# Layer 1: new timetable for the next group's back-transposes and SiLU batches in the last band, with the waits that follow from it

A Trainium2 kernel in raw Bass, reviewed for correctness before it was run.

## The reference

~~~python
import numpy as np
import jax
import jax.numpy as jnp
def _softmax(x, axis=-1):
    return jax.nn.softmax(x, axis=axis)
def _gelu(x):
    return jax.nn.gelu(x, approximate=True)
def _silu(x):
    return jax.nn.silu(x)
def _sigmoid(x):
    return jax.nn.sigmoid(x)
def _layernorm(x, axis=-1, eps=1e-5):
    m = jnp.mean(x, axis=axis, keepdims=True)
    v = jnp.var(x, axis=axis, keepdims=True)
    return (x - m) / jnp.sqrt(v + eps)
def _scatter_add(tgt, idx, src, axis=0):
    return tgt.at[idx].add(src)
def _segment_sum(src, seg, n):
    return jax.ops.segment_sum(src, seg, n)
kernel_name = 'mk_conv_seq_d2_conv_nchw96_679cf8'
def setup_inputs(seed: int = 0):
    np.random.seed(seed)
    _w = jnp.asarray
    def _rec_inputs():
        import jax
        import jax.numpy as jnp
        _gk = jax.random.key(seed)
        x = 7.572e-06 + 1 * jax.random.normal(jax.random.fold_in(_gk, 1), (32, 96, 56, 56), jnp.float32)
        return x
    x = _rec_inputs()
    def _L0_conv_setup():
        import jax, jax.numpy as jnp
        import numpy as np
        LN_EPS = 1e-05
        key = jax.random.key(seed)
        ks = jax.random.split(key, 8)
        dim, B, H, W = (96, 32, 56, 56)
        return {'x': jax.random.normal(ks[0], (B, dim, H, W), jnp.float32), 'conv_w': jax.random.normal(ks[1], (dim, 1, 7, 7), jnp.float32) * 0.05, 'conv_b': jax.random.normal(ks[2], (dim,), jnp.float32) * 0.05, 'ln_g': jnp.ones((dim,), jnp.float32), 'ln_b': jnp.zeros((dim,), jnp.float32), 'w1': jax.random.normal(ks[3], (dim, 4 * dim), jnp.float32) * 0.05, 'b1': jax.random.normal(ks[4], (4 * dim,), jnp.float32) * 0.05, 'w2': jax.random.normal(ks[5], (4 * dim, dim), jnp.float32) * 0.05, 'b2': jax.random.normal(ks[6], (dim,), jnp.float32) * 0.05, 'layer_scale': jnp.ones((dim, 1, 1), jnp.float32)}
    _L0_conv_all = _L0_conv_setup()
    _L0_conv_in = {k: v for k, v in _L0_conv_all.items() if k in ('conv_w', 'conv_b', 'ln_g', 'ln_b', 'w1', 'b1', 'w2', 'b2', 'layer_scale', )}
    del _L0_conv_all
    def _L1_conv_setup():
        import jax, jax.numpy as jnp
        import numpy as np
        B_SZ, D, H, W = (32, 96, 64, 64)
        N = 4
        R = 6
        K = 5
        EPS = 1e-09
        LOG_EPS = float(np.log(EPS))
        def _forward(x, conv_w, conv_b, x_proj_w, dt_w, dt_b, A_logs, Ds):
            B, C, h, w = x.shape
            L = h * w
            x = jax.lax.conv_general_dilated(x, conv_w, window_strides=(1, 1), padding=((K // 2, K // 2), (K // 2, K // 2)), dimension_numbers=('NCHW', 'OIHW', 'NCHW'), feature_group_count=C)
            x = x + conv_b[None, :, None, None]
            x = jax.nn.silu(x)
            xs = x.reshape(B, C, L)
            x_dbl = jnp.einsum('kd,bdl->bkl', x_proj_w, xs)
            dts, Bs, Cs = (x_dbl[:, :R], x_dbl[:, R:R + N], x_dbl[:, R + N:])
            delta = jax.nn.softplus(jnp.einsum('dr,brl->bdl', dt_w, dts) + dt_b[None, :, None])
            A = -jnp.exp(A_logs)
            log_dA = jnp.maximum(delta[:, :, None, :] * A[None, :, :, None], LOG_EPS)
            P = jnp.exp(jnp.cumsum(log_dA, axis=-1))
            dB_u = delta[:, :, None, :] * Bs[:, None, :, :] * xs[:, :, None, :]
            hs = P * jnp.cumsum(dB_u / jnp.maximum(P, EPS), axis=-1)
            y = jnp.einsum('bdnl,bnl->bdl', hs, Cs) + xs * Ds[None, :, None]
            return y.reshape(B, C, h, w)
        key = jax.random.key(seed)
        ks = jax.random.split(key, 8)
        x = jax.random.normal(ks[0], (B_SZ, D, H, W), dtype=jnp.float32)
        conv_w = jax.random.normal(ks[1], (D, 1, K, K), dtype=jnp.float32) * (1.0 / K)
        conv_b = jax.random.normal(ks[2], (D,), dtype=jnp.float32) * 0.02
        x_proj_w = jax.random.normal(ks[3], (R + 2 * N, D), dtype=jnp.float32) * D ** (-0.5)
        dt_w = jax.random.uniform(ks[4], (D, R), dtype=jnp.float32, minval=-R ** (-0.5), maxval=R ** (-0.5))
        dt = jnp.exp(jax.random.uniform(ks[5], (D,), dtype=jnp.float32) * (np.log(0.1) - np.log(0.001)) + np.log(0.001))
        dt = jnp.clip(dt, 0.0001, None)
        dt_b = dt + jnp.log(-jnp.expm1(-dt))
        A_logs = jnp.log(jnp.broadcast_to(jnp.arange(1, N + 1, dtype=jnp.float32), (D, N)))
        Ds = jnp.ones((D,), dtype=jnp.float32)
        return {'x': x, 'conv_w': conv_w, 'conv_b': conv_b, 'x_proj_w': x_proj_w, 'dt_w': dt_w, 'dt_b': dt_b, 'A_logs': A_logs, 'Ds': Ds}
    _L1_conv_all = _L1_conv_setup()
    _L1_conv_in = {k: v for k, v in _L1_conv_all.items() if k in ('conv_w', 'conv_b', 'x_proj_w', 'dt_w', 'dt_b', 'A_logs', 'Ds', )}
    del _L1_conv_all
    return {
        "x": x,
        "L0_conv_conv_w": _L0_conv_in["conv_w"],
        "L0_conv_conv_b": _L0_conv_in["conv_b"],
        "L0_conv_ln_g": _L0_conv_in["ln_g"],
        "L0_conv_ln_b": _L0_conv_in["ln_b"],
        "L0_conv_w1": _L0_conv_in["w1"],
        "L0_conv_b1": _L0_conv_in["b1"],
        "L0_conv_w2": _L0_conv_in["w2"],
        "L0_conv_b2": _L0_conv_in["b2"],
        "L0_conv_layer_scale": _L0_conv_in["layer_scale"],
        "L1_conv_conv_w": _L1_conv_in["conv_w"],
        "L1_conv_conv_b": _L1_conv_in["conv_b"],
        "L1_conv_x_proj_w": _L1_conv_in["x_proj_w"],
        "L1_conv_dt_w": _L1_conv_in["dt_w"],
        "L1_conv_dt_b": _L1_conv_in["dt_b"],
        "L1_conv_A_logs": _L1_conv_in["A_logs"],
        "L1_conv_Ds": _L1_conv_in["Ds"],
    }
def reference(x, L0_conv_conv_w, L0_conv_conv_b, L0_conv_ln_g, L0_conv_ln_b, L0_conv_w1, L0_conv_b1, L0_conv_w2, L0_conv_b2, L0_conv_layer_scale, L1_conv_conv_w, L1_conv_conv_b, L1_conv_x_proj_w, L1_conv_dt_w, L1_conv_dt_b, L1_conv_A_logs, L1_conv_Ds):
    import jax
    import jax.numpy as jnp
    def _L0_conv_ref(x, conv_w, conv_b, ln_g, ln_b, w1, b1, w2, b2, layer_scale):
        import jax, jax.numpy as jnp
        import numpy as np
        LN_EPS = 1e-05
        dim = x.shape[1]
        h = jax.lax.conv_general_dilated(x, conv_w, window_strides=(1, 1), padding=((3, 3), (3, 3)), dimension_numbers=('NCHW', 'OIHW', 'NCHW'), feature_group_count=dim)
        h = h + conv_b[None, :, None, None]
        h = jnp.transpose(h, (0, 2, 3, 1))
        mu = jnp.mean(h, axis=-1, keepdims=True)
        var = jnp.var(h, axis=-1, keepdims=True)
        h = (h - mu) * jax.lax.rsqrt(var + LN_EPS) * ln_g + ln_b
        h = jax.nn.gelu(jnp.einsum('bhwc,cf->bhwf', h, w1) + b1, approximate=False)
        h = jnp.einsum('bhwf,fc->bhwc', h, w2) + b2
        h = jnp.transpose(h, (0, 3, 1, 2)) * layer_scale[None]
        return h + x
    def _L1_conv_ref(x, conv_w, conv_b, x_proj_w, dt_w, dt_b, A_logs, Ds):
        import jax, jax.numpy as jnp
        import numpy as np
        B_SZ, D, H, W = (32, 96, 64, 64)
        N = 4
        R = 6
        K = 5
        EPS = 1e-09
        LOG_EPS = float(np.log(EPS))
        def _forward(x, conv_w, conv_b, x_proj_w, dt_w, dt_b, A_logs, Ds):
            B, C, h, w = x.shape
            L = h * w
            x = jax.lax.conv_general_dilated(x, conv_w, window_strides=(1, 1), padding=((K // 2, K // 2), (K // 2, K // 2)), dimension_numbers=('NCHW', 'OIHW', 'NCHW'), feature_group_count=C)
            x = x + conv_b[None, :, None, None]
            x = jax.nn.silu(x)
            xs = x.reshape(B, C, L)
            x_dbl = jnp.einsum('kd,bdl->bkl', x_proj_w, xs)
            dts, Bs, Cs = (x_dbl[:, :R], x_dbl[:, R:R + N], x_dbl[:, R + N:])
            delta = jax.nn.softplus(jnp.einsum('dr,brl->bdl', dt_w, dts) + dt_b[None, :, None])
            A = -jnp.exp(A_logs)
            log_dA = jnp.maximum(delta[:, :, None, :] * A[None, :, :, None], LOG_EPS)
            P = jnp.exp(jnp.cumsum(log_dA, axis=-1))
            dB_u = delta[:, :, None, :] * Bs[:, None, :, :] * xs[:, :, None, :]
            hs = P * jnp.cumsum(dB_u / jnp.maximum(P, EPS), axis=-1)
            y = jnp.einsum('bdnl,bnl->bdl', hs, Cs) + xs * Ds[None, :, None]
            return y.reshape(B, C, h, w)
        return _forward(x, conv_w, conv_b, x_proj_w, dt_w, dt_b, A_logs, Ds)
    def _gn(v, G=32, eps=1e-5):
        B_, C_, H_, W_ = v.shape
        g = v.reshape(B_, G, C_ // G, H_, W_)
        m = jnp.mean(g, axis=(2, 3, 4), keepdims=True)
        s = jnp.var(g, axis=(2, 3, 4), keepdims=True)
        return ((g - m) / jnp.sqrt(s + eps)).reshape(v.shape)
    def _ln_c(v, eps=1e-6):
        m = jnp.mean(v, axis=1, keepdims=True)
        s = jnp.var(v, axis=1, keepdims=True)
        return (v - m) / jnp.sqrt(s + eps)
    def _ln_t(v, eps=1e-5):
        m = jnp.mean(v, axis=-1, keepdims=True)
        s = jnp.var(v, axis=-1, keepdims=True)
        return (v - m) / jnp.sqrt(s + eps)
    def _to_tokens(v):
        B_, C_, H_, W_ = v.shape
        return v.reshape(B_, C_, H_ * W_).transpose(0, 2, 1)
    def _from_tokens(t, like):
        B_, C_, H_, W_ = like.shape
        return t.transpose(0, 2, 1).reshape(B_, C_, H_, W_)
    x = _L0_conv_ref(x, L0_conv_conv_w, L0_conv_conv_b, L0_conv_ln_g, L0_conv_ln_b, L0_conv_w1, L0_conv_b1, L0_conv_w2, L0_conv_b2, L0_conv_layer_scale)
    x = _L1_conv_ref(x, L1_conv_conv_w, L1_conv_conv_b, L1_conv_x_proj_w, L1_conv_dt_w, L1_conv_dt_b, L1_conv_A_logs, L1_conv_Ds)
    return x
_drawn_inputs = setup_inputs
def setup_inputs(seed=0):
    import zlib
    import numpy as np
    out = dict(_drawn_inputs(seed))
    spreads = {'L0_conv_ln_g': (1.0, 0.2),
     'L0_conv_ln_b': (0.0, 0.3),
     'L0_conv_layer_scale': (1.0, 0.2),
     'L1_conv_Ds': (1.0, 0.2)}
    factors = {'L1_conv_conv_b': 2.892, 'L1_conv_dt_w': 4.693}
    for name, (base, spread) in spreads.items():
        noise = np.random.default_rng([zlib.crc32(name.encode()), seed]).standard_normal(out[name].shape)
        drawn = base * np.exp(spread * noise) if base else spread * noise
        out[name] = jnp.asarray(drawn.astype(out[name].dtype))
    for name, factor in factors.items():
        out[name] = (out[name] * factor).astype(out[name].dtype)
    return out
~~~

## The kernel before

This version passed the check below.

Parts that the change does not touch are left out, as marked.

~~~python
from contextlib import ExitStack
import numpy as np
import concourse.bass as bass
from concourse import mybir
F32 = mybir.dt.float32
F32R = mybir.dt.float32r
ALU = mybir.AluOpType
ACT = mybir.ActivationFunctionType
AX_X = mybir.AxisListType.X
ds = bass.ds
IMAGES, C, H, W = 32, 96, 56, 56
L = H * W
GI = 4
GROUPS = IMAGES // GI
ROWS = 2
TOK = ROWS * W
IMG_BLK = H // ROWS
BLOCKS = GI * IMG_BLK
BLKS = 4
BT = BLKS * TOK
BANDS = L // BT
UNITS = GI * BANDS
BANK = 512
CQ = 4
QUNITS = C // CQ
TW = 4
# ... lines 27 to 33 left out
FF = 4 * C
FT = FF // 128
FS = 2
LN_EPS = 1e-5
CHUNK = 7
CHUNKS = BLOCKS // CHUNK
# ... lines 40 to 44 left out
CB = 32
CBS = C // CB
# ... lines 47 to 49 left out
HALVES = 2
SLABS = 3
AHEAD = 5
ZSTEPS = 4
U_SLOTS = 4
U_AHEAD = U_SLOTS - 1
B_AHEAD = U_AHEAD + 1
DA_SLOTS = 4
N, R = 4, 6
EPS = 1e-9
TILES = GI * C // 128
STEPS = TILES * N
XB = 32
DT0 = 4 * GI
XD = N * XB
assert GI == N and DT0 + 2 * R <= XB
def window_copy(win, ps_stage, n):
    i, part = n // TURNS1, n % TURNS1
# ... lines 68 to 70 left out
def layer0(nc, groups, x, t1, consts, x1):
    xrow = x.rearrange("b c h w -> (b c) (h w)")
    ximg = x.rearrange("b c h w -> (b c) h w")
    with ExitStack() as ctx:
        def sb(name, shape, dt=F32):
            return ctx.enter_context(nc.sbuf_tensor(name, shape, dt))
        def pb(name):
            return ctx.enter_context(nc.psum_tensor(name, [128, BANK], F32))
        def sem(name):
            return ctx.enter_context(nc.semaphore(name))
# ... lines 81 to 162 left out
        BORDERS = 4
        TURNS = GI * TURNS1
        TURN = {BANDS * (i - 1) + 3 + k: i * TURNS1 + 2 * k for i in range(1, GI) for k in range(TURNS1 // 2)}
        PREPARED = 5
        last = groups - 1
        @block.sync
        def _(sp):
# ... lines 170 to 201 left out
            def group(g, more):
# ... lines 203 to 205 left out
                for q in range(QUNITS):
                    if more or q + SLOTS1 < QUNITS:
                        sp.wait_ge(conv_done, g * QUNITS + q + 1)
                        load_taps((q + SLOTS1) % QUNITS)
                for u in range(UNITS):
                    if more and (u == 0 or u % BANDS == BANDS - 1) and (u + 1) // BANDS + 1 < GI:
                        i = (u + 1) // BANDS + 1
                        sp.wait_ge(win_turned, (g + 1) * TURNS + TURNS1 * i)
# ... lines 214 to 252 left out
        def _(dve):
# ... lines 254 to 281 left out
            def ln(g, c, step):
# ... lines 283 to 300 left out
                elif step == 4:
                    dve.wait_ge(ln_ss_ready, n)
                    nc.vector.tensor_scalar(ln_var[k][:, :], ln_ss[k][:, :], 1.0 / C, LN_EPS, ALU.mult,
                                            ALU.add).then_inc(ln_var_ready, 1)
                else:
                    dve.wait_ge(rstd_ready, n)
                    nc.vector.tensor_tensor(blocks, blocks, ln_rstd[k][:, :].unsqueeze(2).broadcast_to(wide),
# ... lines 308 to 322 left out
            def group(g, more):
                for q in range(QUNITS):
                    dve.wait_ge(conv_done, g * QUNITS + q + 1)
                    nc.vector.tensor_tensor(
# ... lines 327 to 329 left out
                        ALU.add).then_inc(conv_kept, 1)
                    if q > 0 and q % 2 == 0:
                        channel_sums(g, q // 2 - 1)
                channel_sums(g, QUNITS // 2 - 1)
# ... lines 334 to 343 left out
                for u in range(UNITS):
                    if u + 1 < UNITS:
                        normed(g, u + 1)
                    if more and u in TURN:
                        keep_windows(g + 1, TURN[u])
                    for c, step in ln_at[u]:
# ... lines 350 to 358 left out
            for n in range(0, TURNS, 2):
                keep_windows(0, n)
                k = n // TURNS1 + 1
                if n == k * TURNS1 - 2 and k < GI:
                    dve.wait_ge(staged_in, 16 * (GI - 1))
                    dve.wait_ge(win_turned, k * TURNS1)
# ... lines 365 to 372 left out
        def _(act):
# ... lines 374 to 394 left out
            def group(g, more):
# ... lines 396 to 405 left out
                for u in range(UNITS):
                    gelu(g, u)
                    if more and u == 0:
                        keep_windows(g + 1, 7)
                    if u + 1 < UNITS:
                        hn_high_part(g, u + 1)
                    for t in range(FS):
                        h_high_part(g, u, t)
                    if more and u in TURN:
                        keep_windows(g + 1, TURN[u] + 1)
                    for c in range(2, CHUNKS):
# ... lines 417 to 426 left out
        def _(pe):
            def turn_windows(f, first, n):
                i, part = n // TURNS1, n % TURNS1
                if part == 0:
                    pe.wait_ge(xpad_ready, (f * GI + i + 1) * 16)
                if n >= 2:
                    pe.wait_ge((win_kept_dve, win_kept_act)[n % 2], f * (TURNS // 2) + n // 2)
                elif not first:
                    pe.wait_ge(conv_kept, f * QUNITS)
                pixels = xpad[:, :, :].rearrange("p r w -> p (r w)")
# ... lines 437 to 490 left out
            def group(g, more):
# ... lines 492 to 499 left out
                for u in range(UNITS):
                    up(g, u)
                    if more and u == 0:
                        for n in (6, 7):
                            turn_windows(g + 1, False, n)
                    if u + 1 < UNITS:
                        back(g, u + 1)
                    if more and u in TURN:
                        turn_windows(g + 1, False, TURN[u])
                        turn_windows(g + 1, False, TURN[u] + 1)
# ... lines 510 to 525 left out
def layer1(nc, groups, x1, t2, consts, out):
    x1img = x1.rearrange("r (h w) -> r h w", h=H)
    with ExitStack() as ctx:
        def sb(name, shape, dt=F32):
            return ctx.enter_context(nc.sbuf_tensor(name, shape, dt))
        def pb(name):
            return ctx.enter_context(nc.psum_tensor(name, [128, BANK], F32))
        def sem(name):
            return ctx.enter_context(nc.semaphore(name))
        ident = sb("ident2", [128, 128])
        xproj = sb("xproj", [128, TILES, XD])
        dtw = [sb(f"dtw_{part}", [XD, TILES, 128], F32R) for part in ("high", "low")]
        sel = sb("sel", [XD, 2, TILES, 128], F32R)
        low_rows = sb("low_rows", [XD, 1])
        skip = sb("skip", [128, TILES, 128])
        ds_col = sb("ds_col", [128, TILES])
        dt_bias = sb("dt_bias", [128, TILES])
        conv_bias = sb("conv_bias", [128, TILES])
        a_neg = sb("a_neg", [128, TILES, N])
        zeros = sb("zeros", [128, STEPS])
        q_first = sb("q_first", [128, STEPS])
        xpad = sb("x1pad", [C, H + 2 * PAD2, COLS2])
        win = [sb(f"win2_{i}", [WIN2, CB, GI, NWIN2]) for i in range(2)]
        taps = [sb(f"taps2_{i}", [WIN2, CQ, KT2, TOK]) for i in range(SLOTS2)]
        conv = sb("conv2", [TOK, IMG_BLK, GI * C])
        xs = sb("xs", [128, TILES, L])
        xd = sb("xd", [XD, BT])
        high = sb("high", [XD, BT], F32R)
        parts = [sb(f"parts{i}", [XD, BT], F32R) for i in range(3)]
        z_pos = sb("z_pos", [128, TILES, BT])
        z_log = sb("z_log", [128, TILES, BT])
        delta = sb("delta", [128, TILES, BT])
        dxs = sb("dxs", [128, TILES, BT])
        d_a = [sb(f"d_a{i}", [128, BT]) for i in range(DA_SLOTS)]
        q = [sb(f"q{i}", [128, BT]) for i in range(2)]
        b_rows = [sb(f"b_rows{i}", [128, BT]) for i in range(2)]
        u = [sb(f"u{i}", [128, BT]) for i in range(U_SLOTS)]
        hc = [sb(f"hc{i}", [128, BT]) for i in range(2)]
        q_last = sb("q_last", [128, STEPS])
        h_last = sb("h_last", [128, STEPS])
        y = [sb(f"y{i}", [128, BT]) for i in range(2)]
        ps_front = [pb(f"ps_front{i}") for i in range(2)]
        ps_prep = [pb(f"ps_prep{i}") for i in range(2)]
        ps_b = [pb(f"ps_b{i}") for i in range(2)]
        ps_c = pb("ps_c")
        ps_y = pb("ps_y")
        consts_in = sem("consts2_in")
        prepared = sem("prepared2")
        slab_ready = [sem(f"slab_ready{i}") for i in range(SLABS)]
        taps_ready = [sem(f"taps2_ready{i}") for i in range(SLOTS2)]
        front_done = sem("front_done")
        front_kept = sem("front_kept")
        back_done = sem("back2_done")
        xs_kept = sem("xs_kept")
        xd_done = sem("xd_done")
        xd_ready = sem("xd_ready")
        parts_ready = sem("parts_ready")
        z_done = sem("z_done")
        dtw_high = sem("dtw_high")
        a_ready = sem("a_ready")
        ident_in = sem("ident2_in")
        xpad_zero = sem("x1pad_zero")
        z_step = sem("z_step")
        delta_ready = sem("delta_ready")
        dxs_ready = sem("dxs_ready")
        d_a_ready = sem("d_a_ready")
        b_ready = sem("b_ready")
        c_ready = sem("c_ready")
        clamp_done = sem("clamp_done")
        q_done = sem("q_done")
        u_done = sem("u_done")
        gated = sem("gated")
        b_kept = sem("b_kept")
        h_done = sem("h_done")
        hc_done = sem("hc_done")
        q_kept = sem("q_kept")
        h_kept = sem("h_kept")
        y_done = sem("y_done")
        y_kept = sem("y_kept")
        y_stored = [sem(f"y_stored{i}") for i in range(2)]
        block = ctx.enter_context(nc.Block())
        last = groups - 1
        CONSTS = 16 * 8
        BORDERS = 4
        PREPARED = 2 + TILES + 3
        S = BANDS * STEPS
        RUNS = BANDS * TILES
        FRONT = CBS * (GI * TURNS2 + CB // CQ)
        turns = [[("turn", cb, i, p) for i in range(GI) for p in range(TURNS2)] for cb in range(CBS)]
        units = list(turns[0])
        assert len(turns[0]) == CB // CQ
        for cb in range(CBS):
            for cu in range(CB // CQ):
                units.append(("conv", cb, cu, 0))
                if cb + 1 < CBS:
                    units.append(turns[cb + 1][cu])
        pieces = [(i, piece) for i in range(FRONT) for piece in range(1 if units[i][0] == "turn" else HALVES)]
        assert len(pieces) <= S - STEPS
        last_piece = {i: s for s, (i, _) in enumerate(pieces)}
        step_of = [s for s, (i, piece) in enumerate(pieces) if piece == 0]
        turn_unit = [units.index(("turn", k // GI, k % GI, TURNS2 - 1)) for k in range(CBS * GI)]
        conv_unit = [units.index(("conv", k // (CB // CQ), k % (CB // CQ), 0)) for k in range(QUNITS)]
        back_at = {0: range(0, 4), 1: range(4, 6), 8: range(6, 10), 9: range(10, 14), 11: range(14, 21)}
        silu_at = {1: (0, 6), 9: (6, 14), 11: (14, 21)}
        back_banks = ps_prep + ps_front
        PROJECT_AT = (0, 1, 2)
        XD_AT = 3
        SPLIT_AT = 4
        DELTA_AT = [(4,6,8)] * (BANDS - 1) + [(4, 5, 6)]
        Z_AT = [(5,7,9)] * (BANDS - 1) + [(5, 6, 7)]
        SUM_AT = (7, 9, 11)
        def parts_slot(b):
            return 2 if b == 0 else b % 2
        def next_band(g, b):
            return (g, b + 1) if b + 1 < BANDS else (g + 1, 0)
        @block.sync
        def _(sp):
            sp.dma_start(ident[:, :], consts["ident"]).then_inc(ident_in, 16)
            small = [(xproj[:, :, :], consts["xproj"]),
                     (xs[:, 0, 0:2 * TILES * 128], consts["sel"]),
                     (xs[:, 1, 0:TILES * 128], consts["dtw"]),
                     (ds_col[:, :], consts["ds"]), (dt_bias[:, :], consts["dt_bias"]),
                     (conv_bias[:, :], consts["cb2"]), (low_rows[:, :], consts["low_rows"]),
                     (a_neg[:, :, :], consts["a_logs"])]
            def load_slab(f, first, k):
                if k >= SLABS:
                    sp.wait_ge(front_done, f * FRONT + turn_unit[k - SLABS] + 1)
                elif not first:
                    sp.wait_ge(front_done, (f - 1) * FRONT + turn_unit[k - SLABS] + 1)
                rows = slice(CB * (k % SLABS), CB * (k % SLABS) + CB)
                sp.dma_start(xpad[rows, PAD2:PAD2 + H, PAD2:PAD2 + W],
                             x1img[ds((f * GI + k % GI) * C + CB * (k // GI), CB), :, :]
                             ).then_inc(slab_ready[k % SLABS], 16)
            def load_taps(f, first, k):
                if k >= SLOTS2:
                    sp.wait_ge(front_done, f * FRONT + conv_unit[k - SLOTS2] + 1)
                elif not first:
                    sp.wait_ge(front_done, (f - 1) * FRONT + conv_unit[k - SLOTS2] + 1)
                sp.dma_start(taps[k % SLOTS2][:, :, :, :], t2[k]).then_inc(taps_ready[k % SLOTS2], 16)
            loads = [(load_slab, k, turn_unit[k] - TURNS2 + 1) for k in range(CBS * GI)]
            loads += [(load_taps, k, conv_unit[k]) for k in range(QUNITS)]
            loads.sort(key=lambda load: load[2])
            sp.wait_ge(xpad_zero, BORDERS)
            for n, (load, k, _) in enumerate(loads):
                if n == SLABS:
                    for dst, src in small:
                        sp.dma_start(dst, src).then_inc(consts_in, 16)
                load(0, True, k)
            def store(g, r):
                b, t = r // TILES, r % TILES
                sp.wait_ge(y_kept, g * RUNS + r + 2)
                sp.dma_start(out[ds(g * GI * C + t * 128, 128), b * BT:(b + 1) * BT],
                             y[r % 2][:, :]).then_inc(y_stored[r % 2], 16)
            def first_slabs(f):
                for load, k, _ in loads[:SLABS]:
                    load(f, False, k)
            def group(g, ahead):
                todo = loads[SLABS:] if ahead else []
                for s in range(S):
                    if ahead == 2 and s == S - 2 * STEPS:
                        first_slabs(g + 2)
                    while todo and step_of[todo[0][2]] <= s + AHEAD:
                        load, k, _ = todo.pop(0)
                        load(g + 1, False, k)
                    if s >= N + 2 and (s - N - 2) % N == 0:
                        store(g, (s - N - 2) // N)
                store(g, RUNS - 1)
            if last:
                first_slabs(1)
            if last > 1:
                with sp.Fori(0, last - 1) as g:
                    group(g, 2)
            if last:
                group(last - 1, 1)
            group(last, 0)
            for p in range(2):
                sp.wait_ge(y_stored[p], (groups * ((RUNS + 1 - p) // 2) + 1) * 16)
        @block.gpsimd
        def _(pool):
            nc.gpsimd.memset(zeros[:, :], 0.0).then_inc(prepared, 1)
            nc.gpsimd.memset(q_first[:, :], float(np.float32(1) / np.float32(EPS))).then_inc(prepared, 1)
            pool.sem_inc(y_stored[0], 16)
            pool.sem_inc(y_stored[1], 16)
            pool.sem_inc(y_kept, 1)
            pool.sem_inc(h_done, 1)
            pool.wait_ge(prepared, PREPARED)
            def add(o, a, b):
                return nc.gpsimd.tensor_tensor(o, a, b, ALU.add)
            def split(f, b):
                pool.wait_ge(xd_ready, (f * BANDS + b + 1) * 2)
                nc.gpsimd.tensor_tensor(parts[parts_slot(b)][:, :], xd[:, :], high[:, :],
                                        ALU.subtract).then_inc(parts_ready, 1)
            def sum_delta(f, b, t, first=False):
                pool.wait_ge(z_step, (f * RUNS + b * TILES + t + 1) * ZSTEPS)
                if not first:
                    pool.wait_ge(d_a_ready, (f * BANDS + b - 1) * STEPS + (t + 1) * N)
                    pool.wait_ge(u_done, (f * BANDS + b - 1) * STEPS + (t + 1) * N)
                add(delta[:, t, :], z_pos[:, t, :], z_log[:, t, :]).then_inc(delta_ready, 1)
            def times_x(f, b, t):
                pool.wait_ge(delta_ready, f * RUNS + b * TILES + t + 1)
                nc.gpsimd.tensor_tensor(dxs[:, t, :], delta[:, t, :], xs[:, t, b * BT:(b + 1) * BT],
                                        ALU.mult).then_inc(dxs_ready, 1)
            def times_b(g, s):
                pool.wait_ge(b_kept, g * S + s + 1)
                pool.wait_ge(h_kept, g * S + s - U_SLOTS + 1 + STEPS)
                if s % N == 0:
                    pool.wait_ge(dxs_ready, g * RUNS + s // N + 1)
                nc.gpsimd.tensor_tensor(u[s % U_SLOTS][:, :], dxs[:, s % STEPS // N, :], b_rows[s % 2][:, :],
                                        ALU.mult).then_inc(u_done, 1)
            def group(g, more):
                for s in range(S):
                    b, j = s // STEPS, s % STEPS
                    f, fb = next_band(g, b)
                    prepare = more or b + 1 < BANDS
                    pool.wait_ge(q_done, g * S + s + 1)
                    q_from = q[s % 2][:, BT - 1:BT] if b + 1 < BANDS else q_first[:, 0:1]
                    add(q_last[:, j:j + 1], q_from, zeros[:, 0:1]).then_inc(q_kept, 1)
                    if prepare and j == SPLIT_AT:
                        split(f, fb)
                    if prepare and j in SUM_AT:
                        sum_delta(f, fb, SUM_AT.index(j))
                    if prepare and j - 1 in SUM_AT:
                        times_x(f, fb, SUM_AT.index(j - 1))
                    pool.wait_ge(h_done, g * S + s + 2)
                    h_from = u[s % U_SLOTS][:, BT - 1:BT] if b + 1 < BANDS else zeros[:, 0:1]
                    add(h_last[:, j:j + 1], h_from, zeros[:, 0:1]).then_inc(h_kept, 1)
                    if more or s + U_AHEAD < S:
                        times_b(g, s + U_AHEAD)
                    if prepare and j == STEPS - 1:
                        times_x(f, fb, TILES - 1)
            add(q_last[:, :], q_first[:, :], zeros[:, :]).then_inc(q_kept, STEPS)
# ... lines 757 to 825 left out
        def _(act):
            def keep_front(f, i):
                kind, cb, k, p = units[i]
                act.wait_ge(front_done, f * FRONT + i + 1)
                if kind == "turn":
                    src = ps_front[i % 2][0:WIN2, 0:TW2 * CB].rearrange("p (w c) -> p w c", c=CB)
                    dst = win[cb % 2][:, :, k, p * TW2:(p + 1) * TW2].rearrange("p c w -> p w c")
                else:
                    c0 = cb * CB + k * CQ
                    src = ps_front[i % 2][0:TOK, 0:CQ * BLOCKS].rearrange("p (c i b) -> p c i b", c=CQ, i=GI)
                    dst = conv[:, :, :].rearrange("p b (i c) -> p c i b", i=GI)[:, c0:c0 + CQ, :, :]
                nc.scalar.activation(dst, src, ACT.Copy).then_inc(front_kept, 1)
            def silus(f, lo, hi):
                act.preload_act_table_set("silu_and_others")
                for r in range(lo, hi):
                    b, t = r // TILES, r % TILES
                    act.wait_ge(back_done, f * RUNS + r + 1)
                    nc.scalar.activation(xs[:, t, b * BT:(b + 1) * BT], back_banks[r % 4][:, 0:BT], ACT.Silu,
                                         bias=conv_bias[:, t:t + 1]).then_inc(xs_kept, 1)
                act.preload_act_table_set("natural_log_exp_and_others")
            def keep_xd(f, b, first=False):
                act.wait_ge(xd_done, f * BANDS + b + 1)
                if not first:
                    act.wait_ge(parts_ready, f * BANDS + b)
                nc.scalar.activation(xd[:, :], ps_prep[0][:, 0:BT], ACT.Copy).then_inc(xd_ready, 1)
                nc.scalar.activation(high[:, :], ps_prep[0][:, 0:BT], ACT.Identity,
                                     scale=low_rows[:, 0:1]).then_inc(xd_ready, 1)
            def softplus(f, b, t, late, first=False):
                n = (f * RUNS + b * TILES + t) * ZSTEPS
                bias = dt_bias[:, t:t + 1]
                if late:
                    act.wait_ge(z_step, n + 3)
                    nc.scalar.activation(z_log[:, t, :], z_log[:, t, :], ACT.Ln, bias=1.0).then_inc(z_step, 1)
                    return
                act.wait_ge(z_done, f * RUNS + b * TILES + t + 1)
                if not first:
                    act.wait_ge(delta_ready, f * RUNS + (b - 1) * TILES + t + 1)
                src = ps_prep[(1 + t) % 2][:, 0:BT]
                nc.scalar.activation(z_log[:, t, :], src, ACT.Abs, bias=bias).then_inc(z_step, 1)
                nc.scalar.activation(z_pos[:, t, :], src, ACT.Relu, bias=bias).then_inc(z_step, 1)
                act.wait_ge(z_step, n + 2)
                nc.scalar.activation(z_log[:, t, :], z_log[:, t, :], ACT.Exp, scale=-1.0).then_inc(z_step, 1)
            def exp_a(g, s, first=False):
                b, t, n = s % S // STEPS, s % STEPS // N, s % N
                if n == 0:
                    act.wait_ge(delta_ready, g * RUNS + s // N + 1)
                if not first:
                    act.wait_ge(h_done, g * S + s - DA_SLOTS + 2)
                nc.scalar.activation(d_a[s % DA_SLOTS][:, :], delta[:, t, :], ACT.Exp,
                                     scale=a_neg[:, t, n:n + 1]).then_inc(d_a_ready, 1)
            def keep_b(g, s, first=False):
                act.wait_ge(b_ready, g * S + s + 1)
                if not first:
                    act.wait_ge(u_done, g * S + s - 1)
                nc.scalar.activation(b_rows[s % 2][:, :], ps_b[s % 2][:, 0:BT], ACT.Copy).then_inc(b_kept, 1)
            def keep_y(g, r):
                act.wait_ge(y_done, g * RUNS + r + 1)
                act.wait_ge(y_stored[r % 2], (g * ((RUNS + 1 - r % 2) // 2) + r // 2 + 1) * 16)
                nc.scalar.activation(y[r % 2][:, :], ps_y[:, 0:BT], ACT.Copy).then_inc(y_kept, 1)
            def group(g, more):
                for s in range(S):
                    b, j = s // STEPS, s % STEPS
                    f, fb = next_band(g, b)
                    ahead = s + DA_SLOTS - 1
                    if more or ahead < S:
                        exp_a(g, ahead)
                    if more and s - 1 in last_piece.values():
                        keep_front(g + 1, pieces[s - 1][0])
                    if s >= N + 1 and (s - N - 1) % N == 0:
                        keep_y(g, (s - N - 1) // N)
                    if more or s + B_AHEAD < S:
                        keep_b(g, s + B_AHEAD)
                    if more or b + 1 < BANDS:
                        if j == XD_AT + (b + 1 == BANDS):
                            keep_xd(f, fb)
                        if j - 1 in Z_AT[b]:
                            softplus(f, fb, Z_AT[b].index(j - 1), True)
                        if j in Z_AT[b]:
                            softplus(f, fb, Z_AT[b].index(j), False)
                    if more and b + 1 == BANDS and j in silu_at:
                        silus(f, *silu_at[j])
                keep_y(g, RUNS - 1)
            act.preload_act_table_set("natural_log_exp_and_others")
            act.wait_ge(consts_in, CONSTS)
            nc.scalar.activation(a_neg[:, :, :], a_neg[:, :, :], ACT.Exp).then_inc(a_ready, 1)
            for i in range(FRONT):
                keep_front(0, i)
            act.wait_ge(prepared, PREPARED)
            silus(0, 0, RUNS)
            keep_xd(0, 0, True)
            for t in range(TILES):
                softplus(0, 0, t, False, True)
                softplus(0, 0, t, True, True)
            for s in range(DA_SLOTS - 1):
                exp_a(0, s, True)
            for s in range(B_AHEAD):
                keep_b(0, s, s < 2)
            if last:
                with act.Fori(0, last) as g:
                    group(g, True)
            group(last, False)
        @block.tensor
        def _(pe):
            def front_waits(f, i, first=False):
                kind, cb, k, p = units[i]
                if i < 2 and not first:
                    pe.wait_ge(xs_kept, f * RUNS)
                if kind == "turn":
                    slab = cb * GI + k
                    pe.wait_ge(slab_ready[slab % SLABS], (f * (CBS * GI // SLABS) + slab // SLABS + 1) * 16)
                    if i >= 2:
                        pe.wait_ge(front_kept, f * FRONT + i - 1)
                else:
                    n = cb * (CB // CQ) + k
                    pe.wait_ge(taps_ready[n % SLOTS2], (f * (QUNITS // SLOTS2) + n // SLOTS2 + 1) * 16)
                    pe.wait_ge(front_kept, f * FRONT + (i if k == 0 else i - 1))
            def front(i, piece):
                kind, cb, k, p = units[i]
                if kind == "turn":
                    slab = cb * GI + k
                    rows = slice(CB * (slab % SLABS), CB * (slab % SLABS) + CB)
                    pixels = xpad[rows, :, :].rearrange("p r w -> p (r w)")
                    for w in range(TW2):
                        mm = nc.tensor.transpose(ps_front[i % 2][0:WIN2, w * CB:(w + 1) * CB],
                                                 pixels[:, (p * TW2 + w) * WIN2:(p * TW2 + w + 1) * WIN2],
                                                 ident[rows, rows])
                else:
                    n = cb * (CB // CQ) + k
                    for c in range(piece * CQ // HALVES, (piece + 1) * CQ // HALVES):
                        for w in range(KT2):
                            mm = nc.tensor.matmul(
                                ps_front[i % 2][0:TOK, c * BLOCKS:(c + 1) * BLOCKS],
                                taps[n % SLOTS2][:, c, w, :],
                                win[cb % 2][:, k * CQ + c, :, w:w + IMG_BLK],
                                start=(w == 0), stop=(w == KT2 - 1))
                if kind == "turn" or piece == HALVES - 1:
                    mm.then_inc(front_done, 1)
            def back(f, r, first=False):
                b, t = r // TILES, r % TILES
                if r == 0:
                    pe.wait_ge(front_kept, (f + 1) * FRONT)
                if r == 0 and not first:
                    pe.wait_ge(z_step, (f * RUNS - 1) * ZSTEPS + 2)
                if r in (8, 9) and not first:
                    pe.wait_ge(z_step, (f * RUNS + r - 7) * ZSTEPS + 2)
                if r >= 4:
                    pe.wait_ge(xs_kept, f * RUNS + r - 3)
                for j in range(BLKS):
                    mm = nc.tensor.transpose(back_banks[r % 4][:, j * TOK:(j + 1) * TOK],
                                             conv[:, b * BLKS + j, t * 128:(t + 1) * 128], ident[0:TOK, 0:TOK])
                mm.then_inc(back_done, 1)
            def project(f, b, t, first=False):
                if t == 0 and b < 2:
                    pe.wait_ge(xs_kept, f * RUNS + (RUNS if b or first else silu_at[1][1]))
                if t == 0 and b > 0:
                    pe.wait_ge(z_step, (f * RUNS + (b - 1) * TILES + 1) * ZSTEPS + 2)
                mm = nc.tensor.matmul(ps_prep[0][:, 0:BT], xproj[:, t, :], xs[:, t, b * BT:(b + 1) * BT],
                                      start=(t == 0), stop=(t == TILES - 1))
                if t == TILES - 1:
                    mm.then_inc(xd_done, 1)
            def delta_rows(f, b, t):
                if t == 0:
                    pe.wait_ge(parts_ready, f * BANDS + b + 1)
                else:
                    pe.wait_ge(z_step, (f * RUNS + b * TILES + t - 1) * ZSTEPS + 2)
                bank = ps_prep[(1 + t) % 2]
                for part in range(2):
                    mm = nc.tensor.matmul(bank[:, 0:BT], dtw[part][:, t, :], parts[parts_slot(b)][:, :],
                                          start=(part == 0), stop=(part == 1))
                mm.then_inc(z_done, 1)
            def spread(bank, which, s):
                b, t, n = s // STEPS, s % STEPS // N, s % N
                rows = slice(n * XB, (n + 1) * XB)
                return nc.tensor.matmul(bank[:, 0:BT], sel[rows, which, t, :], parts[parts_slot(b)][rows, :],
                                        start=True, stop=True)
            def spread_b(g, s, first=False):
                if s % STEPS == 0:
                    pe.wait_ge(parts_ready, g * BANDS + s // STEPS + 1)
                if not first:
                    pe.wait_ge(b_kept, g * S + s - 1)
                spread(ps_b[s % 2], 0, s % S).then_inc(b_ready, 1)
            def spread_c(g, s, first=False):
                if not first:
                    pe.wait_ge(hc_done, g * S + s)
                spread(ps_c, 1, s).then_inc(c_ready, 1)
            def add_y(g, s):
                b, t, n = s // STEPS, s % STEPS // N, s % N
                r = b * TILES + t
                if n == 0:
                    pe.wait_ge(y_kept, g * RUNS + r + 1)
                    nc.tensor.matmul(ps_y[:, 0:BT], skip[:, t, :], xs[:, t, b * BT:(b + 1) * BT],
                                     start=True, stop=False)
                pe.wait_ge(hc_done, g * S + s + 1)
                mm = nc.tensor.matmul(ps_y[:, 0:BT], ident[:, :], hc[s % 2][:, :],
                                      start=False, stop=(n == N - 1))
                if n == N - 1:
                    mm.then_inc(y_done, 1)
            def group(g, more):
                for s in range(S):
                    b, j = s // STEPS, s % STEPS
                    f, fb = next_band(g, b)
                    if more and s < len(pieces) and pieces[s][1] == 0:
                        front_waits(g + 1, pieces[s][0])
                    spread_c(g, s)
                    if more or s + B_AHEAD < S:
                        spread_b(g, s + B_AHEAD)
                    if more and s < len(pieces):
                        front(*pieces[s])
                    if s > 0:
                        add_y(g, s - 1)
                    if b + 1 < BANDS:
                        if j in PROJECT_AT:
                            project(f, fb, PROJECT_AT.index(j))
                    elif more:
                        if j == XD_AT:
                            for t in range(TILES):
                                project(f, fb, t)
                        for r in back_at.get(j, ()):
                            back(f, r)
                    if (more or b + 1 < BANDS) and j in DELTA_AT[b]:
                        delta_rows(f, fb, DELTA_AT[b].index(j))
                add_y(g, S - 1)
            pe.wait_ge(ident_in, 16)
            for i, piece in pieces:
                if piece == 0:
                    front_waits(0, i, True)
                front(i, piece)
            pe.wait_ge(prepared, PREPARED)
            for r in range(RUNS):
                back(0, r, True)
            for t in range(TILES):
                project(0, 0, t, True)
            for t in range(TILES):
                delta_rows(0, 0, t)
            for s in range(B_AHEAD):
                spread_b(0, s, s < 2)
            if last:
                with pe.Fori(0, last) as g:
                    group(g, True)
            group(last, False)
def banded(w, k):
    cols = W + k - 1
    kt = (ROWS + k - 1) // ROWS
    t = np.zeros((C, kt * ROWS, cols, ROWS, W), np.float32)
    for o in range(ROWS):
        for j in range(W):
            t[:, o:o + k, j:j + k, o, j] = w
    t = t.reshape(QUNITS, CQ, kt, ROWS * cols, TOK).transpose(0, 3, 1, 2, 4)
    return np.ascontiguousarray(t)
def lay_out(i):
    def rows(a):
        a = np.tile(a, (GI,) + (1,) * (a.ndim - 1))
# ... lines 1078 to 1108 left out
def program(nc, groups, a, out):
    x1 = nc.dram_tensor("x1_dram", (IMAGES * C, L), F32, kind="Internal").ap()
    layer0(nc, groups, a["x"], a["t1"], a, x1)
    layer1(nc, groups, x1, a["t2"], a, out)
def kernel(**inputs):
# ... lines 1114 to 1117 left out
    a = {name: nc.dram_tensor(f"in_{name}_dram", v.shape, mybir.dt.from_np(v.dtype), kind="ExternalInput").ap()
         for name, v in arrays.items()}
    out = nc.dram_tensor("out_dram", (IMAGES * C, L), F32, kind="ExternalOutput").ap()
# ... lines 1121 to 1124 left out
~~~

## The change

In the last band of each group, the tensor engine transposes the next group's conv rows back to channel-major and the scalar engine applies SiLU to them, through four shared PSUM banks. The change moves only the three runs needed for the first projection to the start of the band and spreads the other eighteen over steps 7 to 11 in smaller batches. The projection now waits for just `TILES` SiLU results. The guard on the `ps_prep` banks moves from runs 8 and 9 to runs 4 and 5, which are now the first to reuse them after the delta rows.

~~~diff
--- before.py
+++ after.py
@@ -624,10 +624,10 @@
         last_piece = {i: s for s, (i, _) in enumerate(pieces)}
         step_of = [s for s, (i, piece) in enumerate(pieces) if piece == 0]
         turn_unit = [units.index(("turn", k // GI, k % GI, TURNS2 - 1)) for k in range(CBS * GI)]
         conv_unit = [units.index(("conv", k // (CB // CQ), k % (CB // CQ), 0)) for k in range(QUNITS)]
-        back_at = {0: range(0, 4), 1: range(4, 6), 8: range(6, 10), 9: range(10, 14), 11: range(14, 21)}
-        silu_at = {1: (0, 6), 9: (6, 14), 11: (14, 21)}
+        back_at = {0: range(0, 3), 7: range(3, 7), 8: range(7, 11), 9: range(11, 15), 11: range(15, 21)}
+        silu_at = {0: (0, 3), 8: (3, 10), 10: (10, 16), 11: (16, 21)}
         back_banks = ps_prep + ps_front
         PROJECT_AT = (0, 1, 2)
         XD_AT = 3
         SPLIT_AT = 4
@@ -965,19 +965,19 @@
                 if r == 0:
                     pe.wait_ge(front_kept, (f + 1) * FRONT)
                 if r == 0 and not first:
                     pe.wait_ge(z_step, (f * RUNS - 1) * ZSTEPS + 2)
-                if r in (8, 9) and not first:
-                    pe.wait_ge(z_step, (f * RUNS + r - 7) * ZSTEPS + 2)
+                if r in (4, 5) and not first:
+                    pe.wait_ge(z_step, (f * RUNS + r - 3) * ZSTEPS + 2)
                 if r >= 4:
                     pe.wait_ge(xs_kept, f * RUNS + r - 3)
                 for j in range(BLKS):
                     mm = nc.tensor.transpose(back_banks[r % 4][:, j * TOK:(j + 1) * TOK],
                                              conv[:, b * BLKS + j, t * 128:(t + 1) * 128], ident[0:TOK, 0:TOK])
                 mm.then_inc(back_done, 1)
             def project(f, b, t, first=False):
                 if t == 0 and b < 2:
-                    pe.wait_ge(xs_kept, f * RUNS + (RUNS if b or first else silu_at[1][1]))
+                    pe.wait_ge(xs_kept, f * RUNS + (RUNS if b or first else TILES))
                 if t == 0 and b > 0:
                     pe.wait_ge(z_step, (f * RUNS + (b - 1) * TILES + 1) * ZSTEPS + 2)
                 mm = nc.tensor.matmul(ps_prep[0][:, 0:BT], xproj[:, t, :], xs[:, t, b * BT:(b + 1) * BT],
                                       start=(t == 0), stop=(t == TILES - 1))
~~~

## The check

The check is the build for the chip, then a run in the instruction-level simulator with its race detector on. The run must end, and the outputs must be finite and agree with the reference within bounds. The ways it can end:

A. it passes
B. a data race: two accesses to the same memory (SBUF, PSUM or DRAM) that nothing orders, a PSUM bank conflict among them
C. a semaphore race: a wait that different increments can meet, or an increment or clear that is not ordered with a wait and can change what the wait sees
D. deadlock or hang: instructions wait on each other for ever, whether the build finds the cycle, the simulator stops, or the run times out
E. NaN or inf turns up in an output or on the way
F. wrong values: finite, but they differ from the reference by more than the check allows
G. a read of memory that was never written or still holds another tile's data, or an access out of bounds
H. the build refuses the kernel: no space, an operand or instruction that the hardware rules do not allow, or a check of the builder such as low-precision accumulation
I. the chip stops the program with an error

## The review, before the run

Sizes: `BANDS` = 7, `TILES` = 3, `STEPS` = 12, `S` = 84, `RUNS` = 21, `B_AHEAD` = 4. The 72 front pieces end at step 71. The edited schedule therefore runs in steps 72 to 83 (j = 0..11) of every trip with `more` true.

**Early runs.**
- `back` 0..2 at j = 0 use `ps_prep[0]`, `ps_prep[1]` and `ps_front[0]`. Run 0 waits for all of `front_kept` and for the previous band's last Abs/Relu on `z_step`. The final `keep_front` precedes SiLU 0..2 in the scalar stream. Safe.
- `project(f, 0, t)` at j = 3 waits for `xs_kept` ≥ f·21 + 3. That covers exactly the three band-0 tiles it reads, and the release of `ps_prep[0]` and `ps_prep[1]`. Safe.

**Bank reuse after the delta rows.**
- Delta rows t = 1 and t = 2 use `ps_prep[0]` and `ps_prep[1]`, which runs 4 and 5 take next.
- The new wait `(f * RUNS + r - 3) * ZSTEPS + 2` means that tile 1's or tile 2's Abs and Relu have finished. Correct.
- Softplus 2 runs at scalar step j = 7. It needs only delta rows from tensor step j = 6 and `spread_b` from earlier in tensor step j = 7. No cycle.

**xs overwrite.** Runs 18..20 write band 6 at j = 11, after the skip matmuls that read it (the last is in tensor step 81). Safe.

**Bank reuse among the back runs.** Run r needs SiLU r − 4, through `pe.wait_ge(xs_kept, f * RUNS + r - 3)`.
- j = 7, runs 3..6: at most 3 is needed, given by SiLU 0..2. Fine.
- j = 8, runs 7..10: 4..7 are needed. The scalar engine does SiLU 3..9 in its own j = 8, and its `keep_b` there needs only the `spread_b` already issued in tensor step j = 8. Fine.
- j = 9, runs 11..14: 8, 9, 10 and 11 are needed. SiLU (3, 10) stops at run 9, so `xs_kept` reaches f·21 + 10. Run 14 reuses the bank of run 10 (`ps_front[0]`) and needs f·21 + 11. SiLU 10 belongs to `10: (10, 16)`, one scalar step later.

**Can the scalar engine reach SiLU 10 while the tensor engine is stopped at run 14?** In scalar step s = 82 the order is `exp_a`, then `keep_b(g, s + B_AHEAD)`, and only afterwards `silus`. `keep_b(g, 86)` waits for `b_ready` ≥ 84g + 87.

The tensor engine issued 4 `spread_b` before the loop, 84 per earlier trip, and 82 in steps 0..81. That makes 84g + 86. The missing one is `spread_b(g, 86)`, in tensor step 82, behind `back(14)` in the same in-order stream.

So the tensor engine at step 81 waits for SiLU 10. The scalar engine at step 82 waits for `spread_b` of tensor step 82. Each count is short by one, and no other engine increments `xs_kept` or `b_ready`. In trip 0, f = 1: the wait is for 32 and the counter stops at 31.

The old table had no such cycle. Its j = 9 runs 10..13 needed at most SiLU 9, and scalar j = 9 processed 6..13 after a `keep_b` that was already satisfied.

**Another forward dependence.** SiLU 15 at scalar j = 10 needs `back(15)` at tensor j = 11. The tensor engine could get there: `spread_b(g, 87)` needs `b_kept` for step 85, done in scalar step 81, and the hc values need only earlier `exp_a` and `keep_b`. It stalls the scalar engine but closes no cycle by itself.

**Does the loop run?** `last` = 7 for 32 images in groups of 4, so the `more` path is taken on the first trip.

Numerics, shapes and operand rules are untouched. No unordered bank or buffer access was found before the stop. The place that deserves the least trust is run 14 in `9: range(11, 15)` against the split between `8: (3, 10)` and `10: (10, 16)`.

A 2%, B 2%, C 1%, D 93%, E 0.5%, F 0.5%, G 0.5%, H 0.3%, I 0.2%.

Forecast: D.

## The result

The version deadlocked.

~~~text
DeadlockException: Deadlock detected!
simulate(): machine quiescent with 17 timeline(s) still parked — deadlock:
  core 0 I-10786: parked on SemWait { wait: SyncWait { sync_type: semaphore, id: 170, ant_name: Some("c_ready"), wait_mode: sem_ge_reg, wait_value: None, wait_reg: Some("DVE_tmp_10595") }, receive_overhead_ns: 7 }
  core 0 I-10788: parked on DeviceAcquire { device: Engine { engine: DVE, component: WAIT_STAGE }, role: OTHER, parts: DeviceParts { mask: 65535, mode: 0 } }
  core 0 I-12372: parked on SemWait { wait: SyncWait { sync_type: semaphore, id: 169, ant_name: Some("b_ready"), wait_mode: sem_ge_reg, wait_value: None, wait_reg: Some("Activation_tmp_12369") }, receive_overhead_ns: 4 }
  core 0 I-15884: parked on DeviceAcquire { device: Engine { engine: PE, component: WAIT_STAGE }, role: OTHER, parts: DeviceParts { mask: 65535, mode: 0 } }
  core 0 I-15884: parked on SemWait { wait: SyncWait { sync_type: semaphore, id: 156, ant_name: Some("xs_kept"), wait_mode: sem_ge_reg, wait_value: None, wait_reg: Some("PE_tmp_15881") }, receive_overhead_ns: 29 }
  core 0 I-15885: parked on DeviceAcquire { device: Engine { engine: PE, component: WAIT_STAGE }, role: OTHER, parts: DeviceParts { mask: 65535, mode: 0 } }
  core 0 I-15886: parked on DeviceAcquire { device: Engine { engine: PE, component: WAIT_STAGE }, role: OTHER, parts: DeviceParts { mask: 65535, mode: 0 } }
  core 0 I-15887: parked on DeviceAcquire { device: Engine { engine: PE, component: WAIT_STAGE }, role: OTHER, parts: DeviceParts { mask: 65535, mode: 0 } }
  core 0 I-15889: parked on DeviceAcquire { device: Engine { engine: PE, component: WAIT_STAGE }, role: OTHER, parts: DeviceParts { mask: 65535, mode: 0 } }
  core 0 I-15891: parked on DeviceAcquire { device: Engine { engine: PE, component: WAIT_STAGE }, role: OTHER, parts: DeviceParts { mask: 65535, mode: 0 } }
  core 0 I-16780: parked on SemWait { wait: SyncWait { sync_type: semaphore, id: 181, ant_name: Some("y_kept"), wait_mode: sem_ge_reg, wait_value: None, wait_reg: Some("SP_tmp_7354") }, receive_overhead_ns: 0 }
  core 0 I-8677: parked on SemWait { wait: SyncWait { sync_type: semaphore, id: 176, ant_name: Some("h_done"), wait_mode: sem_ge_reg, wait_value: None, wait_reg: Some("Pool_tmp_8534") }, receive_overhead_ns: 35 }
  core 0 I-8680: parked on DeviceAcquire { device: Engine { engine: Pool, component: WAIT_STAGE }, role: OTHER, parts: DeviceParts { mask: 65535, mode: 0 } }
  Core 0: PE waits for ACT, ACT waits for PE.
  The program has branches, so an instruction said to be still to come may never run.
[cut]
~~~

## The repair

A later version passed the same check. Against the failing version:

~~~diff
--- before.py
+++ after.py
@@ -619,26 +619,26 @@
                 units.append(("conv", cb, cu, 0))
                 if cb + 1 < CBS:
                     units.append(turns[cb + 1][cu])
         pieces = [(i, piece) for i in range(FRONT) for piece in range(1 if units[i][0] == "turn" else HALVES)]
         assert len(pieces) <= S - STEPS
         last_piece = {i: s for s, (i, _) in enumerate(pieces)}
         step_of = [s for s, (i, piece) in enumerate(pieces) if piece == 0]
         turn_unit = [units.index(("turn", k // GI, k % GI, TURNS2 - 1)) for k in range(CBS * GI)]
         conv_unit = [units.index(("conv", k // (CB // CQ), k % (CB // CQ), 0)) for k in range(QUNITS)]
-        back_at = {0: range(0, 3), 7: range(3, 7), 8: range(7, 11), 9: range(11, 15), 11: range(15, 21)}
-        silu_at = {0: (0, 3), 8: (3, 10), 10: (10, 16), 11: (16, 21)}
+        back_at = {0: range(0, 3), 8: range(3, 7), 9: range(7, 12), 11: range(12, 21)}
+        silu_at = {0: (0, 3), 9: (3, 12), 11: (12, 21)}
         back_banks = ps_prep + ps_front
         PROJECT_AT = (0, 1, 2)
         XD_AT = 3
         SPLIT_AT = 4
-        DELTA_AT = [(4,6,8)] * (BANDS - 1) + [(4, 5, 6)]
-        Z_AT = [(5,7,9)] * (BANDS - 1) + [(5, 6, 7)]
+        DELTA_AT = [(4,6,8)] * (BANDS - 1) + [(5, 6, 7)]
+        Z_AT = [(5,7,9)] * (BANDS - 1) + [(6, 7, 8)]
         SUM_AT = (7, 9, 11)
         def parts_slot(b):
             return 2 if b == 0 else b % 2
         def next_band(g, b):
             return (g, b + 1) if b + 1 < BANDS else (g + 1, 0)
         @block.sync
         def _(sp):
             sp.dma_start(ident[:, :], consts["ident"]).then_inc(ident_in, 16)
             small = [(xproj[:, :, :], consts["xproj"]),
@@ -890,19 +890,19 @@
                     if more or ahead < S:
                         exp_a(g, ahead)
                     if more and s - 1 in last_piece.values():
                         keep_front(g + 1, pieces[s - 1][0])
                     if s >= N + 1 and (s - N - 1) % N == 0:
                         keep_y(g, (s - N - 1) // N)
                     if more or s + B_AHEAD < S:
                         keep_b(g, s + B_AHEAD)
                     if more or b + 1 < BANDS:
-                        if j == XD_AT + (b + 1 == BANDS):
+                        if j == XD_AT:
                             keep_xd(f, fb)
                         if j - 1 in Z_AT[b]:
                             softplus(f, fb, Z_AT[b].index(j - 1), True)
                         if j in Z_AT[b]:
                             softplus(f, fb, Z_AT[b].index(j), False)
                     if more and b + 1 == BANDS and j in silu_at:
                         silus(f, *silu_at[j])
                 keep_y(g, RUNS - 1)
             act.preload_act_table_set("natural_log_exp_and_others")
@@ -1031,19 +1031,19 @@
                         spread_b(g, s + B_AHEAD)
                     if more and s < len(pieces):
                         front(*pieces[s])
                     if s > 0:
                         add_y(g, s - 1)
                     if b + 1 < BANDS:
                         if j in PROJECT_AT:
                             project(f, fb, PROJECT_AT.index(j))
                     elif more:
-                        if j == XD_AT:
+                        if j == XD_AT - 1:
                             for t in range(TILES):
                                 project(f, fb, t)
                         for r in back_at.get(j, ()):
                             back(f, r)
                     if (more or b + 1 < BANDS) and j in DELTA_AT[b]:
                         delta_rows(f, fb, DELTA_AT[b].index(j))
                 add_y(g, S - 1)
             pe.wait_ge(ident_in, 16)
             for i, piece in pieces:
~~~

## Which parts matter

Each of these was run through the same check:

- only the part of the repair at lines 628 to 629 (from `back_at = {0: range(0, 3), 7: range(3, 7), 8: range(7, 11), 9: range(1`) of the failing version: passed the check
- only the part of the repair at lines 634 to 635 (from `DELTA_AT = [(4,6,8)] * (BANDS - 1) + [(4, 5, 6)]`) of the failing version: deadlocked, as before
- only the part of the repair at lines 899 to 899 (from `if j == XD_AT + (b + 1 == BANDS):`) of the failing version: deadlocked, as before
- only the part of the repair at lines 1040 to 1040 (from `if j == XD_AT:`) of the failing version: deadlocked, as before

## Why

**The lines at fault.** They are the two tables, `back_at` with `9: range(11, 15)` and `silu_at` with `8: (3, 10), 10: (10, 16)`. Run r of `back` reuses the bank of run r − 4, so `back` holds `pe.wait_ge(xs_kept, f * RUNS + r - 3)`. Run 14 shares bank 14 % 4 = 2, `ps_front[0]`, with run 10 and needs `xs_kept` ≥ 21f + 11. SiLU 10 makes that increment.

**Code order on the tensor engine.** Step 81 (j = 9) issues `spread_c(g, 81)`, `spread_b(g, 85)`, `add_y(g, 80)`, then `back` 11..14. Only step 82 issues `spread_c(g, 82)` and `spread_b(g, 86)`. So `back` 14 stands ahead of `spread_b(g, 86)`.

**Code order on the scalar engine.** Step 80 (j = 8) does SiLU 3..9, and step 81 does none. Step 82 (j = 10) runs `exp_a(g, 85)`, then `keep_b(g, 86)`, then SiLU 10..15. So `keep_b(g, 86)` stands ahead of SiLU 10.

**The two counts.**
- Runs 11, 12 and 13 need SiLU 7, 8 and 9, which scalar step 80 supplies. `xs_kept` then stays at 21f + 10, one short for run 14.
- `keep_b(g, 86)` waits for `b_ready` ≥ 84g + 87. The four calls before the loop and steps 0..81 of the first trip make 86, and each later trip adds 84. The count stays at 84g + 86, one short.

The tensor engine waits for SiLU 10, and the scalar engine, placed before SiLU 10, waits for `spread_b(g, 86)`. This happens on the first trip that has `more` true.

**The message.** I-15884 is parked on `xs_kept`, I-12372 on `b_ready`, and the tool says `PE waits for ACT, ACT waits for PE.` The vector engine's park on `c_ready` fits `spread_c(g, 82)`, which is also behind `back` 14. The parks on `h_done` and `y_kept` are read here as consequences. The wait values are in registers, so the run and the trip come from the count, not from the message.

**The repair.** Lines 628 to 629 alone passed, so they remove the fault. They set `9: range(7, 12)` against `9: (3, 12)`, and `11: range(12, 21)` against `11: (12, 21)`.
- At j = 9, runs 7..11 need SiLU 3..7. The scalar engine does these in its own step 81, after `keep_b(g, 85)`, and `spread_b(g, 85)` is issued before that step's runs.
- At j = 11, runs 12..20 need SiLU 8..16. SiLU 8..11 are done at j = 9. SiLU 12..16 follow `keep_b(g, 87)`, and `spread_b(g, 87)` is again issued before the runs.

The waits are unchanged and can now be met. This is a cure and does not merely silence the check.

**The other parts.** The change of `DELTA_AT` and `Z_AT`, the earlier `keep_xd` (line 899) and the earlier `project` (line 1040) each deadlocked alone. They leave the cycle's tables in place and only move other work.

The `DELTA_AT` part alone would, by count, stop even earlier. `back` 5 at j = 7 waits for tile 2's softplus, and with `(5, 6, 7)` the `delta_rows` for tile 2 follows it in the same tensor step. The printed result says only that it deadlocked, so where it stopped is not settled.

## On a chip

It would hang on a chip too: each engine's own stream reaches its wait before the instruction that would satisfy the other engine's wait, and no timing changes that. This rests on the code's order, and on the Trainium skill's "Debugging Trainium Hangs", which gives an unsatisfiable set of semaphore waits as a cause of kernel hangs.

## The review in hindsight

The forecast was right, and for the cause that the runs confirm. The deciding step was not to stop at the bank guard. The review found that run 14 "needs f·21 + 11" while `xs_kept` "reaches f·21 + 10". It then asked, "Can the scalar engine reach SiLU 10 while the tensor engine is stopped at run 14?"

Listing scalar step 82 in code order put `keep_b(g, s + B_AHEAD)` before `silus`. Counting `spread_b` gave 84g + 86 against a wait for 84g + 87. Those are the two semaphores on which the tool shows the tensor and scalar engines parked.

Checking the old table the same way showed why it had passed: its j = 9 runs needed at most SiLU 9, and scalar j = 9 supplied it.

The review also noted that SiLU 15 at scalar j = 10 needs `back(15)` at tensor j = 11, and held that this alone closes no cycle. The failing run stopped before that point, and the repair puts both in j = 11, so that claim was not run.

## What to carry to other kernels

When a change moves work between the steps of two in-order engine streams, check each bank-reuse wait against the step in which the other engine frees the bank. Whichever step frees it, and above all where that step is not earlier than the waiting step, list what that engine waits for before it frees the bank. Any wait met only by a later instruction of the stalled engine closes a cycle, here with each count short by one. Guards that are right for memory safety do not show that a schedule can make progress; check the two separately.
